# A change to a kernel

A Trainium2 kernel in raw Bass. Each change is traced through the code before it is run; then its result is given, and at the end why.

## The inputs

From the reference program:

~~~python
kernel_name = 'mk_adj_preln_d4_adj_512_a4b08d'
~~~

The reference program's inputs, by name, type and shape:

~~~text
x: float32 [2708, 512]
adj: float32 [2708, 2708]
L0_gnn_W: float32 [512, 512]
L0_gnn_a: float32 [1024, 1]
L0_gnn_wtrans: float32 [1024, 512]
L1_gnn_W: float32 [512, 512]
L1_gnn_a1: float32 [64, 8]
L1_gnn_a2: float32 [64, 8]
L1_gnn_a_ln: float32 [64]
L1_gnn_b_ln: float32 [64]
L2_gnn_W: float32 [512, 512]
L3_gnn_weight: float32 [512, 512]
L3_gnn_bias: float32 [512]
L3_gnn_node_w: float32 [512, 1]
L3_gnn_edge_w: float32 [512, 512]
~~~

## The kernel

This version passes the check below. Parts that the changes do not touch are left out, as marked.

~~~python
import math
from contextlib import ExitStack
import concourse.bass as bass
from concourse import mybir
F32 = mybir.dt.float32
F16 = mybir.dt.float16
BF16 = mybir.dt.bfloat16
F8 = mybir.dt.float8e5
U32 = mybir.dt.uint32
ALU = mybir.AluOpType
ACT = mybir.ActivationFunctionType
AXX = mybir.AxisListType.X
RMAX = bass.bass_isa.ReduceOp.max
RADD = bass.bass_isa.ReduceOp.add
P = 128
N = 2708
T = -(-N // P)
NP = T * P
LAST = N - (T - 1) * P
D = 512
KC = D // P
H = 8
DH = D // H
IB = T // 2
BW = 2 * P
BIG = 1e30
CLAMP = 1e28
WS = 64.0
# ... lines 29 to 35 left out
def ds(start, size):
    return bass.ds(start, size)
# ... lines 38 to 40 left out
class Kit:
    def __init__(self, nc, stack, prefix):
        self.nc, self.stack, self.prefix, self.semaphores = nc, stack, prefix, []
    def sb(self, name, shape, dt=F32, side=None):
        return self.stack.enter_context(self.nc.sbuf_tensor(f"{self.prefix}_{name}", [P] + list(shape), dt, side=side))
    def ps(self, name, shape, dt=F32):
        return self.stack.enter_context(self.nc.psum_tensor(f"{self.prefix}_{name}", [P] + list(shape), dt))
    def sems(self, names):
        made = [self.nc.alloc_semaphore(f"{self.prefix}_{n}") for n in names.split()]
        self.semaphores += made
        return made
# ... lines 52 to 54 left out
def flat(ap):
    return ap.rearrange("p o d -> p (o d)")
# ... lines 57 to 89 left out
    for first, stop in zip(cuts, cuts[1:]):
# ... lines 91 to 108 left out
        last = pe.matmul(out, a_lo[:, k, :], b_hi[:, k, columns], start=False, stop=(k == KC - 1), skip_group_check=True)
# ... lines 110 to 130 left out
    def scale(self, out, a, s1, op0=ALU.mult, s2=None, op1=ALU.bypass):
# ... lines 132 to 183 left out
    for n, (out, function, of, scale) in enumerate(questions):
        act.wait_ge(asked, n + 1)
        act.activation(out, of, function, scale=scale).then_inc(answered, 1)
def setup(nc, dram, keep):
    with ExitStack() as stack:
        kit = Kit(nc, stack, "setup")
        (loaded, made) = kit.sems("loaded made")
        with nc.Block() as block:
# ... lines 192 to 200 left out
            def _(pool):
                pool.memset(keep["ones16"][:], 1.0).then_inc(made, 1)
                pool.wait_ge(made, 2)
        kit.close()
def prep0(nc, dram, keep):
    with ExitStack() as stack:
        kit = Kit(nc, stack, "p0")
        x_all, h = kit.sb("x_all", [T, D]), kit.sb("h", [2, D])
        hT_hi, hT_lo = kit.sb("hT_hi", [2, KC, P], F16), kit.sb("hT_lo", [2, KC, P], F16)
        w = kit.sb("w", [2, KC, D])
        w_hi, w_lo = kit.sb("w_hi", [2, KC, D], F16), kit.sb("w_lo", [2, KC, D], F16)
        wa = kit.sb("wa", [KC, 2])
        wa_hi, wa_lo = kit.sb("wa_hi", [KC, 2], F16), kit.sb("wa_lo", [KC, 2], F16)
        wo = kit.sb("wo", [2, 2, D], F16)
        wd_hi, wd_lo = kit.sb("wd_hi", [KC, 2 * H], F16), kit.sb("wd_lo", [KC, 2 * H], F16)
        wt, avec = kit.sb("wt", [KC, D]), kit.sb("avec", [KC, 2])
        stats, mv = kit.sb("stats", [2, 6]), kit.sb("mv", [2, 2])
        std, rstd, nmr = kit.sb("std", [2]), kit.sb("rstd", [2]), kit.sb("nmr", [2])
        ugT = kit.sb("ugT", [P])
        tp = kit.ps("tp", [2, KC, P])
        main = kit.ps("main", [2, 2 * D])
# ... lines 222 to 227 stand in the diff
        x_in = kit.sems(" ".join(f"x_in{c}" for c in range(len(CHUNKS))))
        s = dict(zip("stats mv var std rstd nmr".split(),
                     kit.sems("stats mv var std rstd nmr")))
        w_in = kit.sems("w_in0 w_in1")
        (ext_made, top_made, shift_made, ug_link, v_in, voff_made) = kit.sems("ext_made top_made shift_made ug_link v_in voff_made")
        (w_hi_made, w_lo_made, wa_hi_made, wa_lo_made, gate, a_in, wa_made, wa_copied, h_ready, tp_ready, hi_ready, lo_done, prod_done, z_hi_done,
         z_lo_done, uv_done, uvt_ready, uvt_copied, rows_out, hsum_made, zero_made, hs_ready, hs_hi, hs_lo, cs_ready, cd_made) = kit.sems(
            "w_hi_made w_lo_made wa_hi_made wa_lo_made gate a_in wa_made wa_copied h_ready tp_ready hi_ready lo_done prod_done z_hi_done "
            "z_lo_done uv_done uvt_ready uvt_copied rows_out hsum_made zero_made hs_ready hs_hi hs_lo cs_ready cd_made")
        w1 = wt
        a12, a12s, prod = (w[:, i // 2, 2 * (i % 2):2 * (i % 2) + 2].rearrange("p k (h e) -> p (k h) e", e=DH) for i in range(3))
        wprod = [w[:, 1, n, :].rearrange("p (h e) -> p h e", e=DH) for n in range(2)]
        aln, bln = w[:, 1, 2, 0:DH], w[:, 1, 2, DH:2 * DH]
        wsum, wd = (w[:, 1, 3, n * P:n * P + KC * c].rearrange("p (k h) -> p k h", k=KC) for n, c in ((0, H), (1, 2 * H)))
        o_out = kit.sems("o_out0 o_out1")
        (w1_in, a12_in, ln_link, w1_hi_made, w1_lo_made, d_out) = kit.sems("w1_in a12_in ln_link w1_hi_made w1_lo_made d_out")
        x_t = tiles(dram["x0"])
        with nc.Block() as block:
            @block.sync
            def _(sp):
                for ring in (lo_done, prod_done, z_lo_done, uv_done, hsum_made):
                    sp.sem_inc(ring, 2)
# ... lines 250 to 261 left out
                sp.dma_start(aln, dram["aln"].broadcast_to([P, DH])).then_inc(a12_in, 16)
                sp.dma_start(bln, dram["bln"].broadcast_to([P, DH])).then_inc(a12_in, 16)
# ... lines 264 to 270 left out
                for i, part in enumerate((wd_hi, wd_lo)):
                    sp.dma_start(dram["w1s"][i].rearrange("p (k n) -> p k n", n=NX1)[:, :, D:NX1], part[:]).then_inc(d_out, 16)
# ... lines 273 to 279 left out
            def _(act):
                def normalise(t, b):
# ... lines 282 to 284 left out
                    act.activation(h[:, b, :], flat(x_all[:, ds(t, 1), :]), ACT.Relu,
                                   bias=nmr[:, b:b + 1], scale=rstd[:, b:b + 1]).then_inc(h_ready, 1)
                def high(t, b):
                    act.wait_ge(tp_ready, done(t))
                    act.wait_ge(prod_done, free(t))
# ... lines 290 to 296 stand in the diff
                def weights_1(k):
                    act.wait_ge(ln_link, CENTRED[k])
                    if k >= 2:
                        act.wait_ge(o_out[k % 2], 16 * (k // 2))
                    act.activation(wo[:, k % 2, 0], w1[:, k], ACT.Copy, scale=WS).then_inc(w1_hi_made, 1)
                act.sem_inc(tp_ready, 2)
# ... lines 303 to 306 left out
                act.activation(hT_hi[:, 0], tp[:, 1], ACT.Copy).then_inc(hs_hi, 1)
# ... lines 308 to 365 left out
            def _(dve):
                def rest(c):
                    dve.wait_ge(w_hi_made, c + 1)
                    dve.scalar_tensor_tensor(w_lo[:, c], w[:, c], WS, w_hi[:, c], ALU.mult, ALU.subtract).then_inc(w_lo_made, 1)
                def weights_a():
# ... lines 371 to 373 left out
                    dve.tensor_scalar(wa_hi[:], wa[:], WS, None, ALU.mult).then_inc(wa_hi_made, 1)
                    dve.wait_ge(wa_hi_made, 1)
                    dve.scalar_tensor_tensor(wa_lo[:], wa[:], WS, wa_hi[:], ALU.mult, ALU.subtract).then_inc(wa_lo_made, 1)
# ... lines 377 to 399 left out
                def rest_1(k):
# ... lines 401 to 403 left out
                    dve.scalar_tensor_tensor(wo[:, k % 2, 1], w1[:, k], WS, wo[:, k % 2, 0], ALU.mult, ALU.subtract).then_inc(w1_lo_made, 1)
                def dots_split():
                    then(dve.tensor_scalar(wd_hi[:], wd, WS, None, ALU.mult))
                    dve.scalar_tensor_tensor(wd_lo[:], wd, WS, wd_hi[:], ALU.mult, ALU.subtract).then_inc(w1_lo_made, 1)
                def several(*acts):
                    return lambda: [act() for act in acts]
                def split(t, b):
                    dve.wait_ge(hi_ready, t + 1)
                    dve.tensor_tensor(hT_lo[:, b], tp[:, b], hT_hi[:, b], ALU.subtract).then_inc(lo_done, 1)
                def dots(t, b):
                    dve.wait_ge(prod_done, done(t))
# ... lines 415 to 421 stand in the diff
                         (4, lambda t, b: shift(dve, t, b, mv, std, rstd, nmr, h_ready, s, gate)), (0, low),
                         before=[(-3, lambda: rest(0)), (-1, lambda: rest(1)), (-1, weights_a), (2, bias_products), (4, several(lambda: centre(0), lambda: centre(1))),
                                 (6, several(lambda: centre(2), lambda: centre(3))), (8, lambda: dot_columns(0)),
                                 (10, several(lambda: dot_columns(1), lambda: rest_1(0))), (12, several(lambda: dot_columns(2), lambda: rest_1(1))),
                                 (14, lambda: dot_columns(3)), (17, lambda: rest_1(2)), (18, several(lambda: rest_1(3), dots_split))] + [(t0 - 6, lambda c=c: here(c)) for c, (t0, n) in enumerate(CHUNKS)])
                dve.wait_ge(uv_done, done(T - 1))
                dve.wait_ge(voff_made, 1)
                dve.tensor_tensor(ext[:, 0], uv[:, 1], voff[:], ALU.add)
                dve.scalar_tensor_tensor(ext[:, 1], uv[:, 1], -1.0, voff[:], ALU.mult, ALU.add).then_inc(ext_made, 1)
                dve.wait_ge(ext_made, 1)
                dve.tensor_reduce(top[:], ext[:], AXX, ALU.max).then_inc(top_made, 1)
                dve.tensor_copy(ug[:, 0], uv[:, 0]).then_inc(ug_link, 1)
                dve.wait_ge(hs_hi, 1)
                dve.tensor_tensor(hT_lo[:, 0], tp[:, 1], hT_hi[:, 0], ALU.subtract).then_inc(hs_lo, 1)
                dve.wait_ge(shift_made, 1)
                dve.tensor_scalar(ext[:, 0], uv[:, 0], vshift[:, 0:1], None, ALU.add).then_inc(ug_link, 1)
                dve.tensor_scalar(ext[:, 1], uv[:, 0], vshift[:, 1:2], None, ALU.subtract).then_inc(ug_link, 1)
# ... lines 439 to 441 left out
                dve.scalar_tensor_tensor(ug[:, 1:3], uv[:, 0:1].broadcast_to([P, 2, T]), 0.2, ext[:], ALU.mult, ALU.subtract).then_inc(ug_link, 1)
# ... lines 443 to 445 left out
                dve.tensor_scalar(cd[:], main[:, 0, D:2 * D], 1.0 / (WS * N), None, ALU.mult).then_inc(cd_made, 1)
                dve.wait_ge(cd_made, 1)
                dve.scalar_tensor_tensor(cd[:], main[:, 0, 0:D], 1.0 / (WS * N), cd[:], ALU.mult, ALU.subtract).then_inc(cd_made, 1)
        kit.close()
def attention0(nc, dram, keep):
# ... lines 451 to 456 stand in the diff
        at8_pairs = keep["at16"][:].rearrange("p h t c -> p (h t c)")[:, 0:T * P].rearrange("p (h t c) -> p h t c", h=2, c=P)
        x_first = keep["x_first"]
        mv1, sd1 = kit.sb("mv1", [2, 8]), kit.sb("sd1", [3, 2])
        ug_row, one = kit.sb("ug_row", [2, 3, BW]), kit.sb("one", [1])
        u_row, g_row = ug_row[:, :, 0], ug_row[:, :, 1:3]
# ... lines 462 to 487 stand in the diff
            @block.sync
            def _(sp):
                def load_u(ib):
# ... lines 491 to 495 left out
                def load_mask(ib, half):
# ... lines 497 to 501 left out
                    else:
                        sp.dma_start(at32[:, 1, 0:HJ - 1], dram["adjT"][ib, :, HJ:T - 1, :]).then_inc(at_in[1], 16)
                        for r0 in COPIES:
                            sp.dma_start(at32[r0:r0 + LAST, 1, HJ - 1], dram["adjT"][ib, 0:LAST, T - 1, :]).then_inc(at_in[1], 16)
# ... lines 506 to 512 left out
                def store_x(ib):
                    sp.wait_ge(x_made, ib + 1)
# ... lines 515 to 517 left out
                sp.wait_ge(blank_made, 1)
                load_mask(0, 1)
                sp.wait_ge(v_made, 3)
                for r0 in COPIES[1:]:
# ... lines 522 to 528 stand in the diff
                        load_u(ib + 1)
                    load_x(max(ib - 1, 0)) if ib != 1 else None
                    if not more:
                        sp.dma_start(x_first.rearrange("p (q d) -> p q d", q=2), x_blocks("x1")[0]).then_inc(x1_in, 16)
# ... lines 533 to 535 left out
                    else:
                        store_mask(ib, 1)
                        sp.dma_start(keep["w1"][1], dram["w1s"][1]).then_inc(w1_in, 16)
                        for half in range(2):
                            sp.wait_ge(at8_out[half], 16 * IB)
# ... lines 541 to 545 left out
                        load_mask(ib + 1, 1)
                load_x(IB - 1)
                store_x(IB - 1)
            @block.gpsimd
# ... lines 550 to 558 stand in the diff
            @block.scalar
            def _(act):
                def relu(m):
                    ib, j = divmod(m, T)
                    if j == 0:
                        act.wait_ge(u_in[ib % 2], 16 * (ib // 2 + 1))
                    if m == T - 1:
                        act.wait_ge(v_packed, 96)
                    if m >= RR:
                        act.wait_ge(sc_made, m - RR + 1)
                    act.activation(r[:, m % RR, :], u_row[:, ib % 2, :], ACT.Relu, bias=keep["v08"][:, j:j + 1],
                                   scale=0.8).then_inc(r_made, 1)
                def exp(m):
# ... lines 572 to 575 left out
                    act.activation(e[:, m % RE, 0], sc[:, m % RS, 0], ACT.Exp, bias=keep["v02"][:, j:j + 1])
                    act.activation(e[:, m % RE, 1], sc[:, m % RS, 1], ACT.Exp, bias=negv[:, j:j + 1], scale=-1.0).then_inc(e_made, 1)
                def high(m):
                    act.wait_ge(pm_made, m + 1)
                    if m >= RP:
                        act.wait_ge(p_used, m - RP + 1)
                    act.activation(p_hi[:, m % RP], pm[:, m % RM], ACT.Copy).then_inc(hi_made, 1)
# ... lines 583 to 589 left out
                def convert_tile(m):
                    ib, j = divmod(m, T)
                    half, part = divmod(j, HJ)
                    if part == 0:
# ... lines 594 to 596 left out
                    if j < T - 1:
                        last = act.activation(at8[:, half, part], at32[:, half, part], ACT.Copy, saturate=False)
                    else:
                        act.wait_ge(blank_made, 1)
                        last = act.activation(at8[0:64, half, part], at32[0:64, half, part], ACT.Copy, scale=shrink[0:64, 0:1], saturate=False)
                    if part == HJ - 1:
                        last.then_inc(at8_ready[half], 1)
                def minus(ib, q):
                    n = 2 * ib + q
                    act.wait_ge(rden_made, ib + 1)
                    if ib > 0:
# ... lines 608 to 614 stand in the diff
                act.wait_ge(set_up, 1)
                act.activation(den[:, 0, 0:1], one[:], ACT.Exp)
                act.wait_ge(v_made, 3)
                for m in range(3):
                    relu(m)
                exp(0)
                for m in range(UNITS):
# ... lines 622 to 628 left out
                    if ib == IB - 1 and j == 9:
                        act.wait_ge(x1_link, 3)
                        act.activation(sd1[:, 0], sd1[:, 0], ACT.Sqrt).then_inc(x1_root, 1)
                    if ib == IB - 1 and j in (12, 13):
                        act.wait_ge(x1_link, 5)
                        q = j - 12
                        act.activation(x_first[:, q * D:(q + 1) * D], x_first[:, q * D:(q + 1) * D], ACT.Relu, bias=sd1[:, 2, q:q + 1],
# ... lines 636 to 645 stand in the diff
                def scores(m):
                    ib, j = divmod(m, T)
                    if j == 0:
                        dve.wait_ge(u_in[ib % 2], 16 * (ib // 2 + 1))
# ... lines 650 to 654 left out
                def mask(m):
                    ib, j = divmod(m, T)
                    half, part = divmod(j, HJ)
                    if part == 0:
# ... lines 659 to 663 left out
                    dve.scalar_tensor_tensor(pm[:, m % RM], e[:, m % RE], TOP,
                                             at32[:, half, part, :].unsqueeze(1).broadcast_to([P, 2, BW]), ALU.min, ALU.mult).then_inc(pm_made, 1)
                def low(m):
                    dve.wait_ge(hi_made, m + 1)
                    if m >= RP:
                        dve.wait_ge(p_used, m - RP + 1)
                    if m % T < T - 1:
                        dve.tensor_tensor(p_lo[:, m % RP], pm[:, m % RM], p_hi[:, m % RP], ALU.subtract).then_inc(lo_made, 1)
                    else:
                        low = p_hi[COPIES[2]:P, m % RP]
                        dve.tensor_tensor(low, pm[COPIES[2]:P, m % RM], low, ALU.subtract).then_inc(lo_made, 1)
# ... lines 675 to 683 stand in the diff
                                             sums, ALU.mult, ALU.add).then_inc(den_made, 1)
                    dve.wait_ge(den_made, ib + 1)
                    dve.reciprocal(den[:], den[:]).then_inc(rden_made, 1)
                def evacuate(ib, q):
                    n = 2 * ib + q
                    dve.wait_ge(rden_made, ib + 1)
                    dve.wait_ge(acc_made, n + 1)
# ... lines 691 to 699 stand in the diff
                    dve.wait_ge(iso_made, 2 * ib + 2)
                    dve.scalar_tensor_tensor(x[:], y[:], -1.0, x[:], ALU.max, ALU.add).then_inc(plus_made, 1)
                def finish(ib):
                    dve.wait_ge(plus_made, ib + 1)
                    dve.wait_ge(elu_made, ib + 1)
                    dve.scalar_tensor_tensor(x[:], o[:], 1.0, x[:], ALU.min, ALU.add).then_inc(x_made, 1)
# ... lines 706 to 725 left out
                dve.tensor_scalar(keep["v08"][:], uv[:, 1, :], 0.8, None, ALU.mult).then_inc(v_made, 1)
                dve.tensor_scalar(keep["v02"][:], uv[:, 1, :], 0.2, math.log(TOP), ALU.mult, ALU.add).then_inc(v_made, 1)
                dve.tensor_scalar(negv[:], uv[:, 1, :], -0.2, math.log(TOP), ALU.mult, ALU.add).then_inc(v_made, 1)
                scores(0)
                scores(1)
                for m in range(UNITS):
# ... lines 732 to 735 left out
                    if m > 0:
                        low(m - 1)
                    if ib > 0:
                        if j == DEN_AT:
# ... lines 740 to 745 stand in the diff
                            plus(ib - 1)
                        if j == FINISH_AT:
                            finish(ib - 1)
                    if ib + 1 == IB:
                        first_rows(j)
# ... lines 751 to 802 stand in the diff
                    order += [(ib, j, q) for j in range(2, T) for q in range(2)]
                for ib, j, q in order:
                    products(ib, j, q)
        kit.close()
def prep1(nc, dram, keep):
    with ExitStack() as stack:
        kit = Kit(nc, stack, "p1")
        x_all, h = kit.sb("x_all", [T, D]), kit.sb("h", [2, D])
        hT_hi, hT_lo = kit.sb("hT_hi", [2, KC, P], F16), kit.sb("hT_lo", [2, KC, P], F16)
        NX = D + 2 * H
        w_hi, w_lo = (part.rearrange("p (k n) -> p k n", n=NX) for part in keep["w1"])
# ... lines 814 to 818 left out
        w2, w2_hi, w2_lo = kit.sb("w2", [KC, D]), kit.sb("w2_hi", [KC, D], F16), kit.sb("w2_lo", [KC, D], F16)
# ... lines 820 to 828 left out
        main = kit.ps("main", [2, D])
        small = kit.ps("small", [2, 256])
        r, f2, d1, d2, nv = (keep[n] for n in ("r1", "f2", "d1", "d2", "nv"))
        x_in = kit.sems(" ".join(f"x_in{c}" for c in range(len(CH))))
        s = dict(zip("stats mv var std rstd nmr".split(), kit.sems("stats mv var std rstd nmr")))
        c_stored = kit.sems("c_stored0 c_stored1")
        (gate, ln_in, at_in, c_copied, v_in, link, h_ready, tp_ready, hi_ready, lo_done, prod_done, c_made, sq_made, ss_done,
         dots_done, sd_need, sd_made, g_made, g_all, e_need, e_made, up_ready, upt_made, upt_copied,
         rows_out, w2_in, w2_hi_made, w2_lo_made, w2_out, iso_turned, iso_copied, iso_out, iso_in) = kit.sems(
# ... lines 838 to 840 left out
        with nc.Block() as block:
            @block.sync
            def _(sp):
                for ring in (lo_done, prod_done, c_made, sq_made, ss_done, dots_done):
                    sp.sem_inc(ring, 2)
                for stored in c_stored:
                    sp.sem_inc(stored, 16)
                for ring in tuple(s.values()) + (h_ready,):
                    sp.sem_inc(ring, 2)
                for n_c, (t0, n) in enumerate(CH):
                    if t0 + n == T:
                        sp.wait_ge(x1_out, 16 * IB)
                    sp.dma_start(x_all[:, t0:t0 + n, :], x_t[:, t0:t0 + n, :]).then_inc(x_in[n_c], 16)
                sp.dma_start(valid[:], dram["valid"]).then_inc(v_in, 16)
                sp.dma_start(keep["aln"][:], dram["aln"].broadcast_to([P, DH])).then_inc(ln_in, 16)
                sp.dma_start(keep["bln"][:], dram["bln"].broadcast_to([P, DH])).then_inc(ln_in, 16)
                sp.dma_start(w2[:], dram["w2"].rearrange("(k p) n -> p k n", p=P)).then_inc(w2_in, 16)
                sp.wait_ge(iso_copied, 1)
                sp.dma_start(dram["isos"], isoT[0:T, :].bitcast(F16)).then_inc(iso_out, 16)
# ... lines 860 to 866 left out
                sp.wait_ge(at_in, 16 * IB)
# ... lines 868 to 879 left out
            def _(act):
                def normalise(t, b):
# ... lines 882 to 885 left out
                    act.activation(h[:, b, :], flat(x_all[:, ds(t, 1), :]), ACT.Relu,
                                   bias=nmr[:, b:b + 1], scale=rstd[:, b:b + 1]).then_inc(h_ready, 1)
# ... lines 888 to 1014 left out
LS = 2048.0
# ... lines 1016 to 1020 left out
def attention1(nc, dram, keep):
    with ExitStack() as stack:
        kit = Kit(nc, stack, "m1")
# ... lines 1024 to 1027 left out
        HT, WIDE = T // 2, T // 2 * P
# ... lines 1029 to 1049 left out
        nvs, vrow, minus, ones32 = kit.sb("nvs", [H, T]), kit.sb("vrow", [DH]), kit.sb("minus", [1]), kit.sb("ones32", [P])
        aln, bln, iso = keep["aln"], keep["bln"], keep["iso"]
        yo, den = kit.sb("yo", [2, HT, DH]), kit.sb("den", [HT])
        acc, column = kit.ps("acc", [2, 3, 512]), kit.ps("column", [2, 512])
# ... lines 1054 to 1067 left out
        def part(k, hf):
            return slice(hf * HT, (hf + 1) * HT) if k == 0 else slice(0, T)
# ... lines 1070 to 1081 left out
        with nc.Block() as block:
# ... lines 1083 to 1180 left out
            def _(dve):
# ... lines 1182 to 1204 left out
                def shrink(g):
# ... lines 1206 to 1415 left out
            def _(pe):
                def products(g, ch, n, ring):
# ... lines 1418 to 1420 left out
                    for t in range(HT):
                        to = acc[:, g % 2, t // 4, (t % 4) * P + n * DH:(t % 4) * P + (n + 1) * DH]
                        for j in range(nj):
                            mask = ring[:, q % RB, j, t * P:(t + 1) * P]
                            pe.matmul(to, mask, of[:, j0 + j, n, 0], start=(n == 0 and ch == 0 and j == 0 and t % 4 == 0), stop=False,
                                      skip_group_check=True)
                            last = pe.matmul(to, mask, of[:, j0 + j, n, 1], start=False, stop=(ch == NC - 1 and j == nj - 1),
                                             skip_group_check=True)
# ... lines 1429 to 1460 left out
def midpoint_factors(ch, sm, ss, v, factor):
    den, nn, rr, t1, t2, ln, ee, un, xn, th = (v[:, i, :] for i in range(10))
# ... lines 1463 to 1524 left out
def midpoint2(nc, dram, keep):
    with ExitStack() as stack:
        kit = Kit(nc, stack, "m2")
        HJ, EA = T // 2, 12
# ... lines 1529 to 1547 left out
        main = kit.ps("main", [2, D])
        small = kit.ps("small", [2, 512])
        hi, lo = tp[:].rearrange("p b k c -> p b (k c)"), main
# ... lines 1551 to 1567 left out
        both = lambda d: slice(2 * d, 2 * d + 2)
# ... lines 1569 to 1582 left out
        with nc.Block() as block:
# ... lines 1584 to 1610 left out
            def _(pe):
# ... lines 1612 to 1668 left out
                def first():
# ... lines 1670 to 1683 left out
            def _(act):
# ... lines 1685 to 1726 left out
                def first():
# ... lines 1728 to 1761 left out
            def _(dve):
# ... lines 1763 to 1829 left out
                def first():
# ... lines 1831 to 1880 left out
def prep3(nc, dram, keep):
    with ExitStack() as stack:
        kit = Kit(nc, stack, "p3")
# ... lines 1884 to 1894 left out
        main = kit.ps("main", [2, D])
# ... lines 1896 to 1904 left out
        with nc.Block() as block:
# ... lines 1906 to 1916 left out
            def _(act):
                def normalise(t, b):
                    act.wait_ge(s["nmr"], t + 1)
                    act.wait_ge(tp_ready, free(t))
                    act.activation(h[:, b, :], flat(x_all[:, ds(t, 1), :]), ACT.Relu,
                                   bias=nmr[:, b:b + 1], scale=rstd[:, b:b + 1]).then_inc(h_ready, 1)
# ... lines 1923 to 1965 left out
            def _(dve):
# ... lines 1967 to 1979 left out
                def low(t, b):
# ... lines 1981 to 1992 left out
def attention3(nc, dram, keep):
    with ExitStack() as stack:
        kit = Kit(nc, stack, "m3")
        CW, SB, RL, RX = 512, 3, 3, 3
        low = nc.dram_tensor("low3", (T, P, (T - 1) * P), F32).ap()
        rows = lambda t: LAST if t == T - 1 else P
        first = lambda t: t * P
# ... lines 2000 to 2011 left out
        x, bias = kit.sb("x", [RX, D]), kit.sb("bias", [D])
        valid, ne, one = kit.sb("valid", [T]), kit.sb("ne", [T]), kit.sb("one", [4, 1])
# ... lines 2014 to 2016 left out
        acc = kit.ps("acc", [2, D])
# ... lines 2018 to 2081 left out
        with nc.Block() as block:
# ... lines 2083 to 2147 left out
            def _(pe):
# ... lines 2149 to 2173 left out
                def sums(t):
                    pe.wait_ge(hil_made, t)
                    pe.wait_ge(lol_made, t)
                    r = rows(t)
                    for k in range(t):
                        pe.matmul(total[0:r], wT_hi[:, t % 2, k, 0:r], keep["ones16"][:, 0:1], start=(k == 0), stop=False,
                                  skip_group_check=True)
                        last = pe.matmul(total[0:r], wT_lo[:, t % 2, k, 0:r], keep["ones16"][:, 0:1], start=False, stop=(k == t - 1),
                                         skip_group_check=True)
                    last.then_inc(rsum_made, 1)
# ... lines 2184 to 2229 left out
            def _(dve):
# ... lines 2231 to 2303 left out
                def subtract(t):
# ... lines 2305 to 2338 left out
                    dve.tensor_scalar(valid[:], keep["iso"][:], -1.0, 1.0, ALU.mult, ALU.add).then_inc(v_link, 1)
# ... lines 2340 to 2379 left out
            def _(act):
# ... lines 2381 to 2392 left out
                def evacuate(t, c):
                    n0, n = EC[t][c]
                    q = BASE[t] + c
                    act.wait_ge(tt_made, q + 1)
                    last = None
                    if pieces(t, c):
                        lo, hi = beyond(t, c)
                        slot = SLOT[t, c]
                        before = writes(slot, earlier(t, c))
                        if before:
                            act.wait_ge(l_out[slot], before)
                        last = act.activation(lw[:, slot, 0:hi - lo], sc[:, q % SB, lo - n0:hi - n0], ACT.Copy)
                    if c == 0 and t + 1 < T:
                        r = rows(t + 1)
                        if t >= 1:
                            act.wait_ge(lou_made, t)
                            if t >= 2:
                                act.wait_ge(lol_made, t - 1)
                        last = act.activation(em[:, (t + 1) % 2, t, 0:r], sc[:, q % SB, P:P + r], ACT.Copy)
                    if last is not None:
                        last.then_inc(sc_used, 1)
                def exp_upper(t):
                    r, b, n0 = rows(t), t % 2, first(t)
                    act.wait_ge(nm_made, t + 1)
                    act.activation(emf[0:r, b, n0:N], emf[0:r, b, n0:N], ACT.Exp, bias=nm[0:r, b, :], accum_out=rs[0:r, b, :]).then_inc(expu_made, 1)
# ... lines 2418 to 2424 left out
                    act.activation(w_hi[0:r, n0:N], emf[0:r, b, n0:N], ACT.Copy).then_inc(hiu_made, 1)
                def exp_lower(t):
# ... lines 2427 to 2430 left out
                    if t >= 2:
                        act.wait_ge(acc_made, t - 1)
                    act.activation(wT_hi[:, b, 0:t, 0:r], lower(t), ACT.Copy).then_inc(hil_made, 1)
                def move(t, g):
# ... lines 2435 to 2437 left out
                    if g == 0 and t >= 2:
                        act.wait_ge(acc_made, t - 1)
                    act.activation(wT_hi[:, t % 2, j0:j0 + nj, 0:r], tw[:, 0, 0:nj, 0:r], ACT.Copy).then_inc(wt_hi, 1)
                act.sem_inc(am_made, 1)
# ... lines 2442 to 2462 left out
def build(nc, dram):
    dram = dram | {"w1s": nc.dram_tensor("w1s", (2, P, KC * (D + 2 * H)), F16).ap(),
                   "w2s": nc.dram_tensor("w2s", (2, P, KC, D), F16).ap(),
                   "at8": nc.dram_tensor("at8", (P, T, NP // 2), F16).ap(), "rows3": nc.dram_tensor("rows3", (3 * T, P), F32).ap(), "isos": nc.dram_tensor("isos", (T, P // 2), F16).ap()}
    with ExitStack() as stack:
        kit = Kit(nc, stack, "keep")
        keep = {"ident": kit.sb("ident", [P]), "ident16": kit.sb("ident16", [P], F16),
                "ones16": kit.sb("ones16", [P], F16), "iso": kit.sb("iso", [T]), "factor": kit.sb("factor", [T]),
                "ab": kit.sb("ab", [2 * H])}
        setup(nc, dram, keep)
        edge = ExitStack()
        kit_edge = Kit(nc, edge, "edge")
        keep["x_first"] = kit_edge.sb("x_first", [2 * D], side="right")[:]
# ... lines 2476 to 2482 stand in the diff
            keep["at16"] = kit_edge.sb("at16", [2, T // 2, BW], F16, side="right")
            keep["w1"] = [keep["at16"][:, half].rearrange("p t c -> p (t c)")[:, 0:KC * (D + 2 * H)] for half in range(2)]
            attention0(nc, dram, keep)
        with ExitStack() as layer:
            kit = Kit(nc, layer, "keep1")
            keep |= {n: kit.sb(n, [H, T]) for n in ("r1", "f2", "d1", "d2", "nv")}
            keep |= {"c": kit.sb("c", [3, T, DH]), "at8": kit.sb("at8", [T, NP // 2], F16),
                     "aln": kit.sb("aln", [DH]), "bln": kit.sb("bln", [DH])}
# ... lines 2491 to 2494 left out
            keep["x_all"] = kit_right.sb("x_all", [T, D], side="right")
            attention1(nc, dram, keep)
        with right:
            keep["rel"] = kit_right.sb("rel", [T, D], side="right")
            keep |= {"ss": kit_right.sb("ss", [2, T], side="right"), "sm": kit_right.sb("sm", [3, T], side="right")}
# ... lines 2500 to 2550 left out
~~~

## The check

Each version is built for the chip and then run in the instruction-level simulator with its race detector on. The run must end, and the outputs must be finite and agree with the reference within bounds. A version can fail by a data race, a semaphore race, a deadlock, NaN or inf, wrong values, a read of memory that it has not written, or a refusal by the build. The simulator fills memory that was never written with NaN and refuses most reads of bytes that still belong to an earlier tile. The race detector takes semaphore waits and drains, with what follows from them, as order. Queue order serves between TensorE's matmuls and transposes, except in the row-tile case below; on another engine it does not order a compute instruction's write after an earlier compute instruction's read, whatever the distance. It also counts as data races, when nothing orders them, two engines on one PSUM bank and 32-partition quadrant, reads included; two matmuls from different row tiles of one tiling mode into one bank and quadrant; and two Pool instructions in which different Q7 cores both read or both write the same 16 partitions, the cores being counted from each operand's start partition. A wait on an engine's compute instruction covers its earlier compute instructions. Most reads of SBUF or PSUM bytes last written under another tensor's name are refused, padding included.

## Change 1, to the kernel above

~~~diff
--- before.py
+++ after.py
@@ -222,6 +222,8 @@
         small = kit.ps("small", [2, 256])
         NX1, CENTRED = D + 2 * H, (5, 7, 9, 11)
         z_hi, z_lo, uv, cd = keep["z_hi"], keep["z_lo"], keep["uv"], keep["cd"]
+        of_tile = lambda z, t: z[:, ds(t, 1), :, 0:D].rearrange("p o s d -> p (o s) d")
+        signs = lambda b: main[:, b, :].rearrange("p (s d) -> p s d", s=2)
         hsum, ones32 = kit.sb("hsum", [D]), kit.sb("ones32", [P])
         ug, ext, top, vshift = kit.sb("ug", [3, T]), kit.sb("ext", [2, T]), kit.sb("top", [2]), kit.sb("vshift", [2])
         voff = kit.sb("voff", [T])
@@ -290,7 +292,7 @@
                     act.activation(hT_hi[:, b], tp[:, b], ACT.Copy).then_inc(hi_ready, 1)
                 def finish(t, b):
                     act.wait_ge(prod_done, done(t))
-                    act.activation(flat(z_hi[:, ds(t, 1), :]), main[:, b, :], ACT.Copy, scale=1 / WS).then_inc(z_hi_done, 1)
+                    act.activation(of_tile(z_hi, t), signs(b), ACT.Copy, scale=1 / WS).then_inc(z_hi_done, 1)
                 def weights(c):
                     act.wait_ge(w_in[c], 16)
                     act.activation(w_hi[:, c], w[:, c], ACT.Copy, scale=WS).then_inc(w_hi_made, 1)
@@ -415,7 +417,7 @@
                     dve.tensor_scalar(uv[:, :, ds(t, 1)], small[:, b, 0:2].unsqueeze(2), 1 / WS, None, ALU.mult).then_inc(uv_done, 1)
                 def low(t, b):
                     dve.wait_ge(z_hi_done, t + 1)
-                    dve.scalar_tensor_tensor(flat(z_lo[:, ds(t, 1), :]), main[:, b, :], 1 / WS, flat(z_hi[:, ds(t, 1), :]),
+                    dve.scalar_tensor_tensor(of_tile(z_lo, t), signs(b), 1 / WS, of_tile(z_hi, t),
                                              ALU.mult, ALU.subtract).then_inc(z_lo_done, 1)
                 here = lambda c: dve.wait_ge(x_in[c], 16)
                 pipeline(dve, (0, dots), (2, split), (5, lambda t, b: moments(dve, t, b, x_all, stats, mv, std, s, gate)),
@@ -451,6 +453,7 @@
     with ExitStack() as stack:
         kit = Kit(nc, stack, "m0")
         HJ, UNITS, TOP = T // 2, IB * T, 2.0 ** 15
+        CA = D - DH
         RR, RS, RE, RM, RP = 2, 3, 2, 3, 5
         at32 = kit.sb("at32", [2, HJ, BW])
         at8 = keep["at16"][:].rearrange("p h t c -> p (h t c)")[:, 0:T * P].bitcast(F8).rearrange("p (h t c) -> p h t c", h=2, c=BW)
@@ -462,26 +465,27 @@
         negv, cd = kit.sb("negv", [T]), keep["cd"]
         r, sc, e, pm = kit.sb("r", [RR, BW]), kit.sb("sc", [RS, 2, BW]), kit.sb("e", [RE, 2, BW]), kit.sb("pm", [RM, 2, BW])
         p_hi, p_lo = kit.sb("p_hi", [RP, 2, BW], F16), kit.sb("p_lo", [RP, 2, BW], F16)
-        ones_packed, shrink = kit.sb("ones_packed", [1], F16), kit.sb("shrink", [1])
+        shrink = kit.sb("shrink", [1])
         COPIES = (0, 32, 64)
         y, o, x = kit.sb("y", [2, D]), kit.sb("o", [2, D]), kit.sb("x", [2, D])
         den = kit.sb("den", [2, 2])
         acc = kit.ps("acc", [3, 2, D])
-        rowsum = kit.ps("rowsum", [2, 512])
+        side_bank = kit.ps("side", [2, 512])
+        side = side_bank[:, :, 0:4 * (DH + 2)].rearrange("p i (q s c) -> p i q s c", q=2, s=2)
         z_hi, z_lo = keep["z_hi"], keep["z_lo"]
-        ones, iso, uv = keep["ones16"], keep["iso"], keep["uv"]
+        iso, uv = keep["iso"], keep["uv"]
         u_in = kit.sems("u_in0 u_in1")
         at_in, at8_ready, at8_out = (kit.sems(f"{n}0 {n}1") for n in ("at_in", "at8_ready", "at8_out"))
         x_out = keep["x1_out"]
         (x1_in, x1_link, x1_root, x1_ready) = kit.sems("x1_in x1_link x1_root x1_ready")
         w1_in = keep["w1_in"]
         (x_in, set_up, v_made, r_made, sc_made, e_made, pm_made, hi_made, lo_made, p_used, acc_made,
-         den_made, rden_made, o_made, y_made, iso_made, iso_found, elu_made, plus_made, x_made, blank_made, v_packed, z_packed, ones_made) = kit.sems(
+         den_made, rden_made, o_made, y_made, iso_made, iso_found, elu_made, plus_made, x_made, blank_made, v_packed, z_packed, ones_made, os_made, ys_made) = kit.sems(
             "x_in set_up v_made r_made sc_made e_made pm_made hi_made lo_made p_used acc_made "
             "den_made rden_made o_made y_made iso_made iso_found elu_made plus_made x_made "
-            "blank_made v_packed z_packed ones_made")
+            "blank_made v_packed z_packed ones_made os_made ys_made")
         DEN_AT, EVACUATE_AT, ISO_AT, PLUS_AT, FINISH_AT = 1, (2, 4), (15, 16), 18, 20
-        O_AT, ELU_AT = (1, 3), 17
+        O_AT, ELU_AT, SIDE_O_AT, SIDE_AT = (1, 3), 17, 6, 8
         x_blocks = lambda name: dram[name].rearrange("(i q p) d -> i p q d", q=2, p=P)
         js = lambda half: slice(half * HJ, (half + 1) * HJ)
         with nc.Block() as block:
@@ -522,7 +526,7 @@
                     for of in (keep["v08"], keep["v02"], negv):
                         sp.dma_start(of[r0:r0 + LAST, T - 1:T], of[0:LAST, T - 1:T], allow_slow_non_contiguous=True).then_inc(v_packed, 16)
                 for r0, part in zip(COPIES[1:], (z_lo, z_hi)):
-                    sp.dma_start(z_hi[r0:r0 + LAST, T - 1, :], part[0:LAST, T - 1, :]).then_inc(z_packed, 16)
+                    sp.dma_start(z_hi[r0:r0 + LAST, T - 1, :, 0:D], part[0:LAST, T - 1, :, 0:D]).then_inc(z_packed, 16)
                 for ib in range(IB):
                     more = ib + 1 < IB
                     if more:
@@ -550,9 +554,9 @@
             def _(pool):
                 pool.memset(one[:], 1.0).then_inc(set_up, 1)
                 pool.wait_ge(set_up, 1)
-                for n, (to, r0, r1, value) in enumerate(((ones_packed, 0, 32, 1.0), (ones_packed, 32, 64, 0.0), (ones_packed, 64, P, 1.0),
-                                                         (shrink, 0, 32, 1.0), (shrink, 32, 64, 1 / LS))):
-                    pool.memset(to[r0:r1, :], value).then_inc(ones_made, 1)
+                ones = z_hi[:].rearrange("p t s d -> p (t s) d")[:, :, D:D + 1]
+                for n, (to, value) in enumerate(((ones, 1.0), (ones[32:64, 2 * T - 2:2 * T], 0.0), (shrink[0:32, :], 1.0), (shrink[32:64, :], 1 / LS))):
+                    pool.memset(to, value).then_inc(ones_made, 1)
                     pool.wait_ge(ones_made, n + 1)
                 pool.memset(at8[:, 1, HJ - 1], 0.0)
                 pool.memset(at32[:, 1, HJ - 1], 0.0).then_inc(blank_made, 1)
@@ -608,7 +612,10 @@
                         act.wait_ge(x_made, ib)
                     if q == 1:
                         act.wait_ge(acc_made, n + 1)
-                    act.activation(o[:, q], acc[:, n % 3, 1], ACT.Identity, scale=den[:, q, 1:2], bias=one[:, 0:1]).then_inc(o_made, 1)
+                    act.activation(o[:, q, 0:CA], acc[:, n % 3, 1, 0:CA], ACT.Identity, scale=den[:, q, 1:2], bias=one[:, 0:1]).then_inc(o_made, 1)
+                def minus_side(ib):
+                    for q in range(2):
+                        act.activation(o[:, q, CA:D], side[:, ib % 2, q, 1, 0:DH], ACT.Identity, scale=den[:, q, 1:2], bias=one[:, 0:1]).then_inc(os_made, 1)
                 def elu(ib):
                     act.wait_ge(iso_made, 2 * ib + 2)
                     act.activation(o[:], y[:], ACT.Exp, bias=one[:, 0:1]).then_inc(elu_made, 1)
@@ -636,10 +643,13 @@
                                        scale=sd1[:, 1, q:q + 1]).then_inc(x1_ready, 1)
                     if ib > 0 and j in O_AT:
                         minus(ib - 1, O_AT.index(j))
+                    if ib > 0 and j == SIDE_O_AT:
+                        minus_side(ib - 1)
                     if ib > 0 and j == ELU_AT:
                         elu(ib - 1)
-                for q in range(2):
-                    minus(IB - 1, q)
+                minus(IB - 1, 0)
+                minus_side(IB - 1)
+                minus(IB - 1, 1)
                 elu(IB - 1)
             @block.vector
             def _(dve):
@@ -675,9 +685,11 @@
                 def denominator(ib):
                     dve.wait_ge(acc_made, 2 * ib + 1)
                     if ib > 0:
+                        dve.wait_ge(os_made, 2 * ib)
                         dve.wait_ge(o_made, 2 * ib)
+                        dve.wait_ge(ys_made, 2 * ib)
                         dve.wait_ge(y_made, 2 * ib)
-                    sums = rowsum[:, ib % 2, 0:4].rearrange("p (q s) -> p q s", s=2)
+                    sums = side[:, ib % 2, :, :, DH]
                     dve.tensor_scalar(iso[:, 2 * ib:2 * ib + 2], sums[:, :, 0], 0.0, None, ALU.is_equal).then_inc(iso_found, 1)
                     dve.wait_ge(iso_found, ib + 1)
                     dve.scalar_tensor_tensor(den[:], iso[:, 2 * ib:2 * ib + 2].unsqueeze(2).broadcast_to([P, 2, 2]), float(N),
@@ -691,9 +703,14 @@
                     dve.wait_ge(o_made, n + 1)
                     if ib > 0:
                         dve.wait_ge(x_made, ib)
-                    dve.scalar_tensor_tensor(y[:, q], acc[:, n % 3, 0], den[:, q, 0:1], o[:, q], ALU.mult, ALU.subtract).then_inc(y_made, 1)
+                    dve.scalar_tensor_tensor(y[:, q, 0:CA], acc[:, n % 3, 0, 0:CA], den[:, q, 0:1], o[:, q, 0:CA], ALU.mult, ALU.subtract).then_inc(y_made, 1)
+                def evacuate_side(ib):
+                    for q in range(2):
+                        dve.wait_ge(os_made, 2 * ib + q + 1)
+                        dve.scalar_tensor_tensor(y[:, q, CA:D], side[:, ib % 2, q, 0, 0:DH], den[:, q, 0:1], o[:, q, CA:D], ALU.mult, ALU.subtract).then_inc(ys_made, 1)
                 def isolated(ib, q):
                     dve.wait_ge(y_made, 2 * ib + q + 1)
+                    dve.wait_ge(ys_made, 2 * ib + q + 1)
                     dve.scalar_tensor_tensor(y[:, q], cd[:], iso[:, 2 * ib + q:2 * ib + q + 1], y[:, q], ALU.mult, ALU.add).then_inc(iso_made, 1)
                 def plus(ib):
                     dve.wait_ge(x_in, 16 * (ib + 1))
@@ -740,6 +757,8 @@
                             denominator(ib - 1)
                         if j in EVACUATE_AT:
                             evacuate(ib - 1, EVACUATE_AT.index(j))
+                        if j == SIDE_AT:
+                            evacuate_side(ib - 1)
                         if j in ISO_AT:
                             isolated(ib - 1, ISO_AT.index(j))
                         if j == PLUS_AT:
@@ -751,52 +770,54 @@
                 low(UNITS - 1)
                 dve.wait_ge(x1_ready, 2)
                 denominator(IB - 1)
-                for q in range(2):
-                    evacuate(IB - 1, q)
+                evacuate(IB - 1, 0)
+                evacuate_side(IB - 1)
+                evacuate(IB - 1, 1)
                 for q in range(2):
                     isolated(IB - 1, q)
                 plus(IB - 1)
                 finish(IB - 1)
             @block.tensor
             def _(pe):
-                def sums(ib, j, q, s, lo):
-                    part = (p_hi, p_lo)[lo][:, (ib * T + j) % RP, s, q * P:(q + 1) * P]
-                    return pe.matmul(rowsum[:, ib % 2, 2 * q + s:2 * q + s + 1], part, (ones if j < T - 1 else ones_packed)[:, 0:1],
-                                     start=(j == 0 and q == 0 and s == 0 and lo == 0), stop=(j == T - 1), skip_group_check=True)
+                def part(m, q, s, low):
+                    return (p_hi, p_lo)[low][:, m % RP, s, q * P:(q + 1) * P]
+                def wide(m, n, q, s, low, z, first, last):
+                    of = slice(0, CA)
+                    return pe.matmul(acc[:, n % 3, s, of], part(m, q, s, low), z[:, m % T, s, of], start=first, stop=last, skip_group_check=True)
+                def narrow(m, q, s, low, z, first, last):
+                    columns = DH + (z is z_hi)
+                    return pe.matmul(side[:, m // T % 2, q, s, 0:columns], part(m, q, s, low), z[:, m % T, s, CA:CA + columns],
+                                     start=first, stop=last, skip_group_check=True)
                 def products(ib, j, q):
                     m, n = ib * T + j, 2 * ib + q
                     if j == 0:
                         if n >= 3:
                             pe.wait_ge(y_made, n - 2)
                         if ib >= 2 and q == 0:
-                            pe.wait_ge(rden_made, ib - 1)
+                            pe.wait_ge(ys_made, 2 * ib - 2)
+                    if m == 0:
+                        pe.wait_ge(ones_made, 2)
                     if m == T - 1:
                         pe.wait_ge(z_packed, 32)
-                        pe.wait_ge(ones_made, 3)
                     pe.wait_ge(lo_made, m + 1)
-                    for s in range(2):
-                        to = acc[:, n % 3, s]
-                        hi, lo = (part[:, m % RP, s, q * P:(q + 1) * P] for part in (p_hi, p_lo))
-                        of = slice(s * D, (s + 1) * D)
-                        last = pe.matmul(to, hi, z_hi[:, j, of], start=(j == 0), stop=(j == T - 1), skip_group_check=True)
-                        if j == T - 1:
-                            continue
-                        pe.matmul(to, hi, z_lo[:, j, of], start=False, stop=False, skip_group_check=True)
-                        pe.matmul(to, lo, z_hi[:, j, of], start=False, stop=False, skip_group_check=True)
                     if j < T - 1:
                         for s in range(2):
-                            for low_part in range(2):
-                                last = sums(ib, j, q, s, low_part)
-                    if j == T - 1 and q == 0:
-                        for qs in range(4):
-                            last = sums(ib, j, qs // 2, qs % 2, 0)
-                    if j == T - 1:
-                        last.then_inc(acc_made, 1)
+                            for low, z in ((0, z_hi), (0, z_lo), (1, z_hi)):
+                                begin = j == 0 and not low and z is z_hi
+                                wide(m, n, q, s, low, z, begin, False)
+                                last = narrow(m, q, s, low, z, begin and q == 0 and s == 0, False)
                         if q == 1:
-                            pe.wait_ge(acc_made, n + 1)
-                            pe.sem_inc(p_used, 1)
-                    elif q == 1:
-                        last.then_inc(p_used, 1)
+                            last.then_inc(p_used, 1)
+                        return
+                    for s in range(2):
+                        last = wide(m, n, q, s, 0, z_hi, False, True)
+                        if q == 0:
+                            for of in range(2):
+                                last = narrow(m, of, s, 0, z_hi, False, True)
+                    last.then_inc(acc_made, 1)
+                    if q == 1:
+                        pe.wait_ge(acc_made, n + 1)
+                        pe.sem_inc(p_used, 1)
                 order = []
                 for ib in range(IB):
                     order += [(ib, j, 0) for j in range(2)] + [(ib, j, 1) for j in range(2)]
@@ -2476,7 +2497,7 @@
         keep["w1_in"], keep["x1_out"] = (nc.alloc_semaphore(n) for n in ("w1_in", "x1_out"))
         with ExitStack() as layer:
             kit = Kit(nc, layer, "keep0")
-            keep |= {"z_hi": kit.sb("z_hi", [T, 2 * D], F16), "z_lo": kit.sb("z_lo", [T, 2 * D], F16),
+            keep |= {"z_hi": kit.sb("z_hi", [T, 2, D + 2], F16), "z_lo": kit.sb("z_lo", [T, 2, D], F16),
                      "uv": kit.sb("uv", [2, T]), "cd": kit.sb("cd", [D]),
                      "v08": kit.sb("v08", [T]), "v02": kit.sb("v02", [T])}
             prep0(nc, dram, keep)
~~~

### Trace

1. Hunks in order.
- prep0: views `of_tile` (z[:, t, :, 0:D]) and `signs` (main[:, b] as [2, 512]), used in ACT `finish` and DVE `low`.
- attention0: CA = 512 − 64 = 448. `ones_packed` and `rowsum` go. PSUM `side_bank` [2, 512] comes, viewed as `side` [i, q, s, 66]. New semaphores `os_made`, `ys_made`. SIDE_O_AT = 6, SIDE_AT = 8.
- SP: the packing DMA is limited to `0:D`.
- Pool: memsets write column D of `z_hi` and `shrink`.
- ACT: `minus` narrowed to 0:CA, new `minus_side`, new tail order.
- DVE: `denominator` gains two waits and reads `side[..., DH]`. `evacuate` narrowed, new `evacuate_side`, `isolated` waits on `ys_made`, new tail order.
- PE: `wide` and `narrow` replace the products and `sums`, with changed waits.
- build: `z_hi` becomes [T, 2, 514], `z_lo` [T, 2, 512].

2. Constants and space. T = 22, LAST = 2708 − 2688 = 20, IB = 11. PSUM: acc is 3·2 banks, side is 2 banks, 8 in total as before. A side bank holds 4·66 = 264 floats; the regions (q, s) start at 0, 66, 132, 198 and use up to 65 columns, so they are disjoint. SBUF grows by 22·2·2·2 = 176 bytes; the total cannot be formed from the printed lines.

3. prep0. `of_tile` writes columns 0:512 of each sign, matching `signs(b)` [2, 512]. Column 512 is written only by the Pool memset; column 513 is never read, because `narrow` takes `CA:CA + 65` = 448:513, last index 512. For `z_lo`, columns = 64, 448:512, inside the row.

4. Pool memsets. `ones` covers [128, 44, 1] with value 1.0 (ones_made 1), then `ones[32:64, 42:44]` = 0 (ones_made 2), then shrink (3, 4). Each is followed by `pool.wait_ge(ones_made, n + 1)`, so no two overlap. PE waits `ones_made, 2` at m == 0, which covers both writes of column 512. Does the packing DMA meet them? It touches only `0:D`, different bytes. The last tile's ones are 1/0/1 over partitions 0:32, 32:64, 64:128, equal to the old `ones_packed`. Is shrink still covered, now that ones_made ends at 4, not 5? ACT's read follows `act.wait_ge(blank_made, 1)`, and the memset incrementing blank_made comes after the waits for all four. Any further wait on ones_made would lie in unprinted lines.

5. Accumulation flags. In bank side[ib % 2], start is set only by `begin and q == 0 and s == 0`, at (ib, 0, 0), the first entry of `order`. The Trainium skill, "PSUM — Partial Sum Buffer", states that the first flag clears the bits of the whole bank and later groups on disjoint columns overwrite at their first write. The first write to each region is (low 0, z_hi) with 65 columns, so the sum column is overwritten as well. `wide` keeps start at j == 0 in its own bank acc[n % 3, s]. The sum column receives hi·1 and lo·1, since (0, z_lo) has 64 columns; that equals the old `sums`. At j = 21, q = 0, both `of` values are written for each s, and the last narrow increments acc_made to 2ib + 1. Matmuls complete in program order, so that count covers all writes of the side bank for block ib.

6. PE reuse of the side bank. At (ib, 0, 0), ib ≥ 2: `pe.wait_ge(ys_made, 2 * ib - 2)`. For ib = 2 this is 2: both evacuate_side(0) reads finished. These waited os_made 1 and 2, covering ACT's reads, and follow denominator(0) on DVE. For ib = 10 the value is 18 = 2·(8 + 1), block 8, same bank. The removed rden_made wait is implied. evacuate_side(ib − 2) sits at j = 8 of block ib − 1 and needs nothing from block ib, so there is no cycle.

7. `den` overwrite. denominator(ib) waits os_made, o_made, ys_made, y_made ≥ 2ib, which covers every reader of den from block ib − 1. Those were issued by j = 8 of the block in which they run, well ahead. No stall.

8. `minus_side(ib)` has no waits of its own. It follows minus(ib, 0) on ACT, which waits `rden_made, ib + 1` and, for ib > 0, `x_made, ib`. rden_made follows denominator's read of the side bank and acc_made 2ib + 1, so the den read and the side read are ordered. The write to o[:, q, 448:512] comes after finish(ib − 1) read o, by x_made, and after evacuate_side(ib − 1), which precedes finish on DVE. In the tail minus(10, 0) still precedes it. `evacuate_side` writes y[:, q, 448:512] after evacuate(ib, 0)'s `x_made, ib` wait, which covers plus and, through elu_made, elu of the earlier block.

9. Two engines on the side bank. `minus_side` issues two ACT reads of bank ib % 2, all 128 partitions:
- A0: `side[:, ib % 2, 0, 1, 0:DH]`, os_made → 2ib + 1.
- A1: `side[:, ib % 2, 1, 1, 0:DH]`, os_made → 2ib + 2.

`evacuate_side` issues two DVE reads of the same bank:
- D0 after `os_made ≥ 2ib + 1`, reading `side[:, ib % 2, 0, 0, 0:DH]`.
- D1 after `os_made ≥ 2ib + 2`.

D0 is ordered after A0, D1 after both. Is D0 ordered against A1? Its own wait is met by A0 alone. The check counts two engines on one bank and quadrant as a race, reads included, and the same skill page says different columns of one bank still collide. An order must come from another wait.

10. Main loop, ib − 1 = 0: A1 is issued at the end of ACT's step m = 28 (j = 6). D0 is issued in DVE's step m = 30, after `low(m - 1)`, which waits `hi_made, 30`, i.e. high(29). If high(29) stands in ACT's step 29 or later, it follows A1 and the wait covers it. The placement of `high` in ACT's loop is in lines left out. No finding is taken here.

11. Tail, ib = 10. ACT: minus(10, 0), A0, A1, minus(10, 1), elu. DVE: low(241), `x1_ready, 2`, denominator(10), evacuate(10, 0), D0, D1, evacuate(10, 1). The waits on ACT results before D0 are hi_made 242, x1_ready 2, os_made and o_made 20, `o_made, n + 1` = 21 (minus(10, 0)) and os_made 21 (A0). All these instructions precede A1 in ACT's queue: minus(10, 0) waits rden_made 11, so nothing after it can be awaited before denominator ends. In the other direction A1 carries no wait on DVE later than rden_made 11. So A1 and D0 both read bank 0, all four quadrants, with nothing between them; both become ready when A0 completes.

12. Remaining places. The acc banks: evacuate waits o_made n + 1 and reads acc[n % 3, 0], while ACT reads acc[n % 3, 1], separate banks. `isolated` waits y_made and ys_made 2ib + q + 1, covering both column ranges of y[:, q]. elu overwrites o after iso_made 2ib + 2, which follows both. p_used still gains one per m. Tail waits: D1 needs os_made 22 from A1, which needs no DVE progress later than rden_made 11, so there is no deadlock. Each DVE instruction has one PSUM input.

13. Weighing. Values, flags, initialisation and counts close. The main-loop pairing of A1 and D0 depends on unprinted placement and may close. The tail pairing for block 10 is unordered on the printed lines on every schedule, and it lies in attention0, before any output is compared. The forecast is a data race on PSUM bank `side[:, 0]` between ACT's second `minus_side` read and DVE's first `evacuate_side` read.

Verdict before the run: it fails with a data race (chance of passing: 7 in 100).

### Result

The version failed with a data race.

~~~text
PsumBankConflict: PSUM bank conflict (core 0): DVE READ(m0_side) and the earlier Activation READ(m0_side) both use PSUM bank 6, partitions 0-31, and nothing orders them: the earlier instruction is Activation instruction #1362 and engine DVE is only synchronized with Activation instructions through #1361.
Prior Instruction I-4238 : ACT Activation out=[dt.float32@m0_o_set+960:[[1024, 128], [1, 64]]] in=[dt.float32@m0_side_set+198:[[1024, 128], [1, 64]], dt.float32@m0_one_set:[[1, 128], [1, 1]], dt.float32@m0_den_set+3:[[4, 128], [1, 1]], 0] func=ActivationFunctionType.Identity  update:S[m0_os_made]++1
Current Instruction I-7072 : DVE TensorScalarPtr wait:S[m0_os_made]>=21 out=[dt.float32@m0_y_set+448:[[1024, 128], [1, 64]]] in=[dt.float32@m0_side_set:[[1024, 128], [1, 64]], dt.float32@m0_den_set:[[4, 128], [1, 1]], dt.float32@m0_o_set+448:[[1024, 128], [1, 64]]] op0=AluOpType.mult reverse0=False op1=AluOpType.subtract reverse1=False apply_transpose=False is_tensor_scalar_addr=False is_scalar_tensor_tensor=True is_tensor_tensor_scan=False negate_second_output=False  update:S[m0_ys_made]++1
~~~

## Trying a fix

Step 11 found this. I-4238 is A1 (`m0_side_set+198`, Activation #1362); I-7072 is D0, whose `S[m0_os_made]>=21` only reaches A0, #1361. The per-`q` wait in `evacuate_side` sets it off. D0 has to wait for both ACT reads, count `2 * ib + 2`.

~~~diff
--- before.py
+++ after.py
@@ -707,5 +707,5 @@
                 def evacuate_side(ib):
                     for q in range(2):
-                        dve.wait_ge(os_made, 2 * ib + q + 1)
+                        dve.wait_ge(os_made, 2 * ib + 2)
                         dve.scalar_tensor_tensor(y[:, q, CA:D], side[:, ib % 2, q, 0, 0:DH], den[:, q, 0:1], o[:, q, CA:D], ALU.mult, ALU.subtract).then_inc(ys_made, 1)
                 def isolated(ib, q):
~~~

For block 10 the wait becomes 22, so A0 and A1 both precede D0 and D1; every earlier block gets the same order. ACT issues both reads before it needs either side result, so no cycle arises, and no count or space total changes. The run had already reached the tail of `attention0`, which clears the main loop. What remains is a hidden fault in the tail, in later phases or in the compared values. Chance of passing: 91 in 100.

The patched version passed the check.

The pass confirms that D0 and D1 now follow both ACT reads in all eleven blocks, with `os_made` 22 reached in the tail and no second fault behind it; the patched version was not run on a chip. It cures the fault. What it gives up is the overlap of D0 with A1, which share a bank and may not overlap. The printed lines show no second place to mend.

## Why change 1 failed

Two engines may not access one PSUM bank and quadrant together, reads and disjoint columns included. The rule stands in the check and in the Trainium skill, "PSUM — Partial Sum Buffer", which reports a collision error and wrong read data on trn2, so a chip is exposed too (not run). Before the change, DVE was the one printed reader of `rowsum`, and `acc_made` and `rden_made` ordered it against PE.

The trace in hindsight. Steps 9 and 11 decided it: step 9 showed that D0's own wait is met by A0 alone, and step 11 found no other wait in the tail that covers A1. Step 10 rested on the left-out placement of `high` and took no finding; that the first report falls in block 10 means that the detector found the pairs of blocks 0 to 9 ordered, likely by `hi_made`. Step 4 left open an unprinted wait on `ones_made`, step 2 the SBUF total; the patched version, differing in one wait, settles both for the build and simulator. The 176 bytes of step 2 are the growth of `z_hi`; they leave out the two bytes, before any padding, that go with `ones_packed`. The last clause of step 11 is too tight: D0 also stands behind evacuate(10, 0) in DVE's queue, so the two reads can overlap but need not.

To carry over. When a change makes two engines access one PSUM bank in the same 32-partition quadrant, whichever the columns and reads included, check that every pair of their accesses is ordered one way or the other, not only the pair in which one needs the other's data. Check the tail after the loop separately, since waits that give order inside the loop may be absent there.
